# A change to a kernel

A Trainium2 kernel in raw Bass. Each change is traced through the code before it is run; then its result is given, and at the end why.

## The inputs

From the reference program:

~~~python
kernel_name = 'mk_adaln_d1_jaxref_r8_32c2e7'
~~~

The reference program's inputs, by name, type and shape:

~~~text
L0_attn_hidden_states: float32 [2, 1024, 256]
L0_attn_c_attn_w: float32 [256, 768]
L0_attn_c_attn_b: float32 [768]
L0_attn_c_proj_w: float32 [256, 256]
L0_attn_c_proj_b: float32 [256]
L0_attn_cam_gate: float32 [128]
L0_attn_cam_w0: float32 [1]
L0_attn_cam_w1: float32 [1]
L0_ffn_proj1: float32 [1024, 256]
L0_ffn_proj1_bias: float32 [1024]
L0_ffn_proj2: float32 [256, 1024]
L0_ffn_proj2_bias: float32 [256]
L0_ffn_gate_w: float32 [256, 8]
L0_c: float32 [2, 256]
L0_wmod: float32 [256, 1536]
~~~

## The kernel

This version passes the check below. Parts that the changes do not touch are left out, as marked.

~~~python
import concourse.bass as bass
from concourse import mybir
from contextlib import ExitStack
F32 = mybir.dt.float32
F32R = mybir.dt.float32r
ACT = mybir.ActivationFunctionType
ALU = mybir.AluOpType
AX = mybir.AxisListType
P = 128
B, S, E, H = 2, 1024, 256, 1024
DK = 128
EC, HC = E // P, H // P
T = S // P
HALF = 512
TH = HALF // P
QSCALE = 0.25
# ... lines 17 to 23 stand in the diff
    x_v = x.rearrange("b (t p) e -> p (b t) e", p=P)
    out_v = out.rearrange("b (t p) e -> p (b t) e", p=P)
    ctx = ExitStack()
    raw, raw_ffn = ExitStack(), ExitStack()
    with ctx:
        def sb(name, shape, dt=F32, scope=ctx):
            return scope.enter_context(nc.sbuf_tensor(name, shape, dt))
        def sem(name):
            return ctx.enter_context(nc.semaphore(name))
        x_all = sb("x_all", [P, B * T, E])
        ident = sb("ident", [P, P])
# ... lines 35 to 45 left out
        wqk_hi, wqk_lo = (sb(f"wqk_{n}", [P, EC, 2 * E], F32R) for n in ("hi", "lo"))
        wv_hi, wv_lo = (sb(f"wv_{n}", [P, EC, NV], F32R) for n in ("hi", "lo"))
        w1_hi, w1_lo = (sb(f"w1_{n}", [P, EC, H], F32R) for n in ("hi", "lo"))
        w2_hi, w2_lo = (sb(f"w2_{n}", [P, HC, E], F32R) for n in ("hi", "lo"))
# ... lines 50 to 52 left out
        rstd = sb("rstd", [P, T])
        xn = sb("xn", [P, TH, E])
        h32 = sb("h32", [P, 2, HALF])
# ... lines 56 to 65 stand in the diff
        with raw_ffn:
            w1_raw = sb("w1_raw", [P, EC, H], scope=raw_ffn)
            w2_raw = sb("w2_raw", [P, HC, E], scope=raw_ffn)
        ht_hi, ht_lo = (sb(f"ht_{n}", [P, EC, S], F32R) for n in ("hi", "lo"))
        with raw:
            wattn_raw = sb("wattn_raw", [P, EC, 3 * E], scope=raw)
            wvt_raw = sb("wvt_raw", [P, EC, E], scope=raw)
            wp_raw = sb("wp_raw", [P, EC, E], scope=raw)
# ... lines 74 to 78 left out
            wmod2_raw = sb("wmod2_raw", [P, EC, 4 * E], scope=raw)
        pt_hi, pt_lo = (sb(f"pt_{n}", [P, 2, T, 2 * P], F32R) for n in ("hi", "lo"))
        gt_hi, gt_lo = (a[:, :, :, :].rearrange("p a t n -> p (a t n)")
                        .rearrange("p (h n) -> p h n", n=HALF) for a in (pt_hi, pt_lo))
        s_ps = [ctx.enter_context(nc.psum_tensor(f"s_ps{i}", [P, 2 * HALF], F32)) for i in range(2)]
        t_ps = [ctx.enter_context(nc.psum_tensor(f"t_ps{i}", [P, HALF], F32)) for i in range(2)]
        a_ps = [ctx.enter_context(nc.psum_tensor(f"a_ps{i}", [P, HALF], F32)) for i in range(2)]
        def s_bank(k):
# ... lines 87 to 92 stand in the diff
        x_in = [sem(f"x_in{i}") for i in range(2 * B)]
        const_ready, ident_ready, bias_ready, lw_ready, exps_ready, plus1_ready, recip_ready, sct_ready, silu_ready, \
            mod1_psum, mod2_psum, mod_copied, mod_ready, gate_psum, gate_copied, gates_spread, gate_abs, gate_sign, gates_ready, \
            wvp_psum, row_psum, row_added, const_other, consts_ready, wqk_hi_ready, wqk_lo_ready, \
            wv_hi_ready, wv_lo_ready, wffn_hi, wffn_lo = (
                sem(n) for n in ("const_ready", "ident_ready", "bias_ready", "lw_ready", "exps_ready", "plus1_ready",
                                 "recip_ready", "sct_ready", "silu_ready", "mod1_psum", "mod2_psum", "mod_copied",
                                 "mod_ready", "gate_psum", "gate_copied", "gates_spread", "gate_abs", "gate_sign", "gates_ready",
# ... lines 101 to 103 left out
        def lsem(name, n):
            s = sem(name)
            per[s] = n
            return s
# ... lines 108 to 113 left out
        h32_ready = lsem("h32_ready", 8)
# ... lines 115 to 117 left out
        qk32_ready = lsem("qk32_ready", 8)
        qkhi_ready = lsem("qkhi_ready", 8)
        qklo_ready = lsem("qklo_ready", 8)
# ... lines 121 to 134 stand in the diff
        qphi_ready = lsem("qphi_ready", T // 2)
        qplo_ready = lsem("qplo_ready", T // 2)
        pv_psum = lsem("pv_psum", T)
# ... lines 138 to 149 left out
        def wait(eng, s, it, k):
            assert 1 <= k <= per[s]
            eng.wait_ge(s, it * per[s] + k)
        def mm3(o, st_hi, st_lo, mv_hi, mv_lo, first=True, last=True):
            nc.tensor.matmul(o, st_hi, mv_hi, start=first, stop=False)
            nc.tensor.matmul(o, st_hi, mv_lo, start=False, stop=False)
            return nc.tensor.matmul(o, st_lo, mv_hi, start=False, stop=last)
        def fillers(b, s):
# ... lines 158 to 170 stand in the diff
        T_JOBS = []
        for b in range(B):
            if b == 0:
                T_JOBS += [(0, "mod", 0)]
# ... lines 175 to 182 stand in the diff
            return t_ps[T_JOBS.index((b, kind, k)) % 2]
        def read_out(jobs, signals, job):
            n = jobs.index(job)
            if n < 2:
                return None
            b, kind, k = jobs[n - 2]
            s = signals[kind]
# ... lines 190 to 194 left out
        def add_result(eng, e, b, t):
# ... lines 196 to 198 left out
            e.tensor_tensor(xt, xt, o1[:, t % 2, :], ALU.add).then_inc(y_ready, 1)
# ... lines 200 to 202 left out
        def _(sp):
# ... lines 204 to 209 left out
            sp.dma_start(wmod1_raw[:, :, :], wm[:, :, 0:2 * E]).then_inc(wmod1_in, 16)
            sp.dma_start(wattn_raw[:, :, 0:2 * E], wa[:, :, 0:2 * E]).then_inc(wqk_in, 16)
# ... lines 212 to 214 left out
            sp.dma_start(wattn_raw[:, :, 2 * E:3 * E], wa[:, :, 2 * E:3 * E]).then_inc(wv_in, 16)
            sp.dma_start(wmod2_raw[:, :, :], wm[:, :, 2 * E:6 * E]).then_inc(wmod2_in, 16)
# ... lines 217 to 233 left out
        def _(pool):
            G = nc.gpsimd
            G.memset(ident[:, :], 0.0).then_inc(const_ready, 1)
            G.memset(minus_half[:, :], -0.5).then_inc(const_ready, 1)
            pool.wait_ge(const_ready, 2)
            G.affine_select(out=ident[:, :], in_=ident[:, :], compare_op=ALU.not_equal, fill=1.0,
                            base=0, pattern=[[-1, P]], channel_multiplier=1).then_inc(ident_ready, 1)
            def inv_std(b, n):
                h = slice((n % 2) * TH, (n % 2 + 1) * TH)
                wait(pool, ve_ready, b, n + 1)
                G.tensor_tensor(rstd[:, h], ve[:, h], minus_half[:, :], ALU.pow).then_inc(rstd_ready, 1)
            def divide_by_sum(b, u):
                wait(pool, rinv_ready, b, u + 1)
                G.tensor_scalar(prob[:, u % 3, :], prob[:, u % 3, :], rinv[:, u:u + 1], 1.0,
                                ALU.mult, ALU.mult).then_inc(pnorm_ready, 1)
            def split_ffn(n):
                src, hi, lo, arrived = (w1_raw, w1_hi, w1_lo, w1_in) if n < 4 else (w2_raw, w2_hi, w2_lo, w2_in)
                src, hi, lo = (a[:, :, :].rearrange("p c n -> p (c n)")[:, (n % 4) * HALF:(n % 4 + 1) * HALF]
                               for a in (src, hi, lo))
                pool.wait_ge(arrived, 16)
                G.tensor_scalar(hi, src, 1.0, 1.0, ALU.mult, ALU.mult).then_inc(wffn_hi, 1)
                pool.wait_ge(wffn_hi, n + 1)
                G.tensor_tensor(lo, src, f(hi), ALU.subtract).then_inc(wffn_lo, 1)
            def attn_const(b, t):
                pool.wait_ge(consts_ready, 1)
                wait(pool, xn_ready, b, 1 + t // TH)
                xt = x_all[:, b * T + t, :]
                G.tensor_tensor(xt, xt, consts[:, b, 0, :], ALU.add).then_inc(xc_ready, 1)
            def attn_residual(b, t):
                wait(pool, o1_ready, b, t + 1)
                wait(pool, xc_ready, b, t + 1)
                xt = x_all[:, b * T + t, :]
                G.tensor_tensor(xt, xt, o1[:, t % 2, :], ALU.add).then_inc(x2_ready, 1)
            def gelu_high(b, n):
                wait(pool, gelu_ready, b, n + 1)
                G.tensor_scalar(gt_hi[:, n % HC, :], f32s[:, n % 3, :], 1.0, 1.0, ALU.mult, ALU.mult)\
                    .then_inc(ghi_ready, 1)
            def ffn_const(b, t):
                wait(pool, xn_ready, b, 3 + t // TH)
# ... lines 273 to 296 stand in the diff
                    if n == 0:
                        attn_residual(b, 7)
                    if n == 2:
                        inv_std(b, 3)
# ... lines 301 to 313 left out
        def _(act):
            A = nc.scalar.activation
            act.wait_ge(cols_in, 16)
            A(exps[:, 0:EC * B], cols_sb[:, C_CT:C_CT + EC * B], ACT.Exp, scale=-1.0).then_inc(exps_ready, 1)
            act.wait_ge(lw_ready, 1)
            A(exps[:, EC * B:EC * B + 1], lw_arg[:, :], ACT.Exp, scale=-1.0).then_inc(exps_ready, 1)
            act.wait_ge(wqk_in, 16)
            A(wqk_hi[:, :, :], wattn_raw[:, :, 0:2 * E], ACT.Copy).then_inc(wqk_hi_ready, 1)
            def affine(b, r):
# ... lines 323 to 327 left out
                A(h32[:, r % 2, :], t_bank(b, "h", r)[:, :], ACT.Identity,
                  scale=modc[:, b, v + 2:v + 3], bias=modc[:, b, v:v + 1]).then_inc(h32_ready, 1)
            def qk_bias(b, j):
                m, h = QK_JOBS[j]
                wait(act, qk_psum, b, j + 1)
                if j >= 3:
                    wait(act, qklo_ready, b, j - 2)
                src = s_bank(j) if j < 4 else a_bank(b, "qk", j)[:, :]
                if m < 2:
                    a = A(f32s[:, j % 3, :], src, ACT.Identity, scale=QSCALE, bias=bq_scaled[:, m:m + 1])
                else:
                    a = A(f32s[:, j % 3, :], src, ACT.Identity, bias=cols_sb[:, C_BK + m - 2:C_BK + m - 1])
# ... lines 340 to 346 stand in the diff
                    if b == 0 and u == 0:
                        act.wait_ge(wv_lo_ready, 1)
                    A(pt_hi[:, (u // 2) % 2, 4 * g:4 * g + 4, (u % 2) * P:(u % 2 + 1) * P],
                      t_bank(b, "p", 2 * u + g)[:, :].rearrange("p (t n) -> p t n", n=P),
                      ACT.Copy).then_inc(pthi_ready, 1)
            def softmax_exp(b, u):
                wait(act, nmax_ready, b, u + 1)
                if u >= 3:
# ... lines 355 to 360 stand in the diff
                    wait(act, qplo_ready, b, p - 1)
                A(th[:, p % 2, :], a_bank(b, "ctx", p)[:, 0:2 * P], ACT.Tanh,
                  scale=cols_sb[:, C_GATE:C_GATE + 1], bias=gate_bias[:, :]).then_inc(tanh_ready, 1)
            def double_gates():
                act.wait_ge(gate_psum, 1)
                for g in range(B):
                    last = A(gates[own_half(g), g, :, :], a_bank(0, "gate", 0)[own_half(g), :]
                             .rearrange("p (v n) -> p v n", v=2), ACT.Copy, scale=2.0)
                last.then_inc(gate_copied, 1)
# ... lines 370 to 377 left out
            for b in range(B):
                if b == 0:
                    act.wait_ge(wv_in, 16)
                    A(wv_hi[:, :, 0:DK], wattn_raw[:, :, 2 * E:2 * E + DK], ACT.Copy)
                    act.wait_ge(wvp_psum, 1)
                    A(wv_hi[:, :, DK:NV], a_bank(0, "wvp", 0)[:, :].rearrange("p (c n) -> p c n", c=EC), ACT.Copy)\
                        .then_inc(wv_hi_ready, 1)
                    affine(0, 2)
                    affine(0, 3)
                for j in range(4):
# ... lines 388 to 409 stand in the diff
                    gelu(b, n)
                affine(b, 6)
# ... lines 412 to 421 left out
        def _(dve):
            V = nc.vector
            dve.wait_ge(cols_in, 16)
            V.tensor_scalar(lw_arg[:, :], cols_sb[:, C_W1:C_W1 + 1], DEPTH, cols_sb[:, C_W0:C_W0 + 1],
                            ALU.mult, ALU.add).then_inc(lw_ready, 1)
            V.tensor_scalar(bq_scaled[:, :], cols_sb[:, C_BQ:C_BQ + 2], QSCALE, None, ALU.mult)
            V.tensor_tensor(gate_bias[:, :], cols_sb[:, C_BVC:C_BVC + 1], cols_sb[:, C_GATE:C_GATE + 1], ALU.mult)
            V.tensor_copy(bvb[:, :, :], cols_sb[:, C_BV:C_BV + 2].rearrange("p (c a) -> p c a", a=1)
                          .to_broadcast([P, EC, P])).then_inc(bias_ready, 1)
            dve.wait_ge(exps_ready, 2)
            V.tensor_scalar(exps[:, :], exps[:, :], 1.0, None, ALU.add).then_inc(plus1_ready, 1)
            dve.wait_ge(plus1_ready, 1)
            V.reciprocal(exps[:, :], exps[:, :]).then_inc(recip_ready, 1)
# ... lines 435 to 439 left out
            V.tensor_copy(scb[:, :, :, :].rearrange("p c b n -> p (c b) n"),
                          sct[:, :, :].rearrange("p c b -> p (c b)").rearrange("p (m a) -> p m a", a=1)
                          .to_broadcast([P, EC * B, P // B])).then_inc(silu_ready, 1)
            def norm_stats(b, n):
# ... lines 444 to 446 left out
                for t in range(h * TH, (h + 1) * TH):
                    if n >= 2:
                        wait(dve, x2_ready, b, t + 1)
                    last = V.bn_stats(bst[:, t, :], x_all[:, b * T + t, :])
                last.then_inc(bst_ready, 1)
                wait(dve, bst_ready, b, n + 1)
                for t in range(h * TH, (h + 1) * TH):
                    last = V.bn_aggr(mv[:, t, :], bst[:, t, :])
                last.then_inc(mv_ready, 1)
# ... lines 456 to 458 left out
            def norm_apply(b, n):
                h = n % 2
                wait(dve, rstd_ready, b, n + 1)
                if n or b:
                    dve.wait_ge(ht_psum, b * 8 + 2 * n)
                for t in range(TH):
                    j = h * TH + t
                    last = V.tensor_scalar(xn[:, t, :], x_all[:, b * T + j, :], mv[:, j, 0:1], rstd[:, j:j + 1],
                                           ALU.subtract, ALU.mult)
                last.then_inc(xn_ready, 1)
            def h_split(b, r):
                h, c = (r // 2) % 2, r % 2
                wait(dve, h32_ready, b, r + 1)
# ... lines 472 to 474 left out
                V.tensor_copy(ht_hi[dst], h32[:, r % 2, :]).then_inc(hhi_ready, 1)
                wait(dve, hhi_ready, b, r + 1)
                V.tensor_tensor(ht_lo[dst], h32[:, r % 2, :], f(ht_hi[dst]), ALU.subtract).then_inc(hlo_ready, 1)
            def qk_split(b, j):
                m, h = QK_JOBS[j]
                hi, lo = (q_hi, q_lo) if m < 2 else (k_hi, k_lo)
                dst = (slice(None), m % 2, slice(h * HALF, (h + 1) * HALF))
                wait(dve, qk32_ready, b, j + 1)
                V.tensor_copy(hi[dst], f32s[:, j % 3, :]).then_inc(qkhi_ready, 1)
                wait(dve, qkhi_ready, b, j + 1)
# ... lines 485 to 491 stand in the diff
                t = th[:, p % 2, :]
                wait(dve, tanh_ready, b, p + 1)
                V.scalar_tensor_tensor(t, t, lw_scaled[:, :], f(q_lo[dst]), ALU.mult, ALU.add).then_inc(qcam_ready, 1)
                wait(dve, qcam_ready, b, 2 * p + 1)
                V.tensor_tensor(t, t, f(q_hi[dst]), ALU.add).then_inc(qcam_ready, 1)
                wait(dve, qcam_ready, b, 2 * p + 2)
                V.tensor_copy(q_hi[dst], t).then_inc(qphi_ready, 1)
                wait(dve, qphi_ready, b, p + 1)
                V.tensor_tensor(q_lo[dst], t, f(q_hi[dst]), ALU.subtract).then_inc(qplo_ready, 1)
            def prob_low(b, u):
                for g in range(2):
                    wait(dve, pthi_ready, b, 2 * u + g + 1)
                    dst = (slice(None), (u // 2) % 2, slice(4 * g, 4 * g + 4), slice((u % 2) * P, (u % 2 + 1) * P))
                    V.tensor_tensor(pt_lo[dst], t_bank(b, "p", 2 * u + g)[:, :].rearrange("p (t n) -> p t n", n=P),
                                    f(pt_hi[dst]), ALU.subtract).then_inc(ptlo_ready, 1)
            def row_max(b, u):
                wait(dve, s_psum, b, u + 1)
                V.tensor_reduce(nmax[:, u:u + 1], s_ps[u % 2][:, :], AX.X, ALU.max, negate=True).then_inc(nmax_ready, 1)
# ... lines 510 to 522 stand in the diff
                if i >= 2:
                    wait(dve, y_ready, b, i - 1)
                else:
                    wait(dve, x2_ready, b, T - 1 + i)
                V.tensor_tensor(o1[:, i % 2, :], a_bank(b, "f2", i)[:, 0:E], gates[:, b, 1, :], ALU.mult)\
# ... lines 528 to 532 left out
            def mod_columns(n):
                dve.wait_ge((mod1_psum, mod2_psum)[n], 1)
                V.tensor_copy(modc[:, :, 4 * n:4 * n + 4],
                              t_bank(0, "mod", n)[:, 0:8].rearrange("p (b v) -> p b v", b=B)).then_inc(mod_copied, 1)
                dve.wait_ge(mod_copied, n + 1)
                c = modc[:, :, 4 * n + 2:4 * n + 4]
                V.tensor_scalar(c, c, 1.0, None, ALU.add).then_inc(mod_ready, 1)
            def finish_gates():
# ... lines 541 to 543 left out
                V.scalar_tensor_tensor(tmp, g2, -1.0, g2, ALU.mult, ALU.max).then_inc(gate_abs, 1)
                dve.wait_ge(gate_abs, 1)
                V.tensor_scalar(g2, g2, 0.0, -0.5, ALU.is_ge, ALU.add).then_inc(gate_sign, 1)
                dve.wait_ge(gate_sign, 1)
                V.scalar_tensor_tensor(g2, tmp, 0.5, g2, ALU.max, ALU.mult).then_inc(gates_ready, 1)
            def finish_consts():
                dve.wait_ge(row_added, 1)
                dve.wait_ge(gates_ready, 1)
                V.tensor_tensor(consts[:, 1, :, :], consts[:, 0, :, :], gates[:, 1, :, :], ALU.mult).then_inc(const_other, 1)
                dve.wait_ge(const_other, 1)
                V.tensor_tensor(consts[:, 0, :, :], consts[:, 0, :, :], gates[:, 0, :, :], ALU.mult).then_inc(consts_ready, 1)
# ... lines 555 to 561 left out
            for b in range(B):
                if b == 0:
                    dve.wait_ge(wv_hi_ready, 1)
                    V.tensor_tensor(wv_lo[:, :, 0:DK], wattn_raw[:, :, 2 * E:2 * E + DK], f(wv_hi[:, :, 0:DK]), ALU.subtract)
                    V.tensor_tensor(wv_lo[:, :, DK:NV], a_bank(0, "wvp", 0)[:, :].rearrange("p (c n) -> p c n", c=EC),
                                    f(wv_hi[:, :, DK:NV]), ALU.subtract).then_inc(wv_lo_ready, 1)
                    h_split(0, 2)
                    h_split(0, 3)
                for j in range(4):
# ... lines 571 to 590 stand in the diff
                            if kind == "qk":
                                qk_split(b, k)
                            if kind == "ctx":
                                q_update(b, k)
                            if kind == "mod":
                                mod_columns(k)
                            if kind == "row":
                                dve.wait_ge(rows_in, 16)
# ... lines 599 to 612 stand in the diff
                    if n == 0:
                        norm_stats(b, 3)
                    if n == 3:
                        norm_apply(b, 3)
# ... lines 617 to 642 left out
        def _(pe):
            M = nc.tensor.matmul
# ... lines 645 to 647 left out
            def t_free(b, kind, k):
                if (w := read_out(T_JOBS, T_READ_OUT, (b, kind, k))) is not None:
                    pe.wait_ge(*w)
            def modulation(n):
# ... lines 652 to 655 left out
                for v in range(4):
                    w, col = (wmod1_raw, v * P) if n == 0 else (wmod2_raw, E + v * P)
                    for k in range(EC):
                        last = M(o[:, :, v], w[:, k, col:col + P], sct[:, k, :], start=k == 0, stop=k == EC - 1)
                last.then_inc((mod1_psum, mod2_psum)[n], 1)
            def gate_rows():
# ... lines 662 to 664 left out
                for v, col in enumerate((0, 3 * E)):
                    for k in range(EC):
                        last = M(a_bank(0, "gate", 0)[:, v * E:(v + 1) * E],
                                 scb[:, k, :, :].rearrange("p b n -> p (b n)"), wmod2_raw[:, k, col:col + E],
                                 start=k == 0, stop=k == EC - 1)
                last.then_inc(gate_psum, 1)
            def fold_projection():
# ... lines 672 to 674 left out
                for m in range(EC):
                    for k in range(EC):
                        last = M(o[:, m * E:(m + 1) * E], wvt_raw[:, k, m * P:(m + 1) * P], wp_raw[:, k, :],
                                 start=k == 0, stop=k == EC - 1)
                last.then_inc(wvp_psum, 1)
            def bias_row():
                pe.wait_ge(bias_ready, 1)
                a_free(0, "row", 0)
                for k in range(EC):
                    last = M(a_bank(0, "row", 0)[:, 0:E], bvb[:, k, :], wp_raw[:, k, :], start=k == 0, stop=k == EC - 1)
                last.then_inc(row_psum, 1)
            def h_transpose(b, r):
# ... lines 687 to 689 left out
                for t in range(TH):
                    last = nc.tensor.transpose(t_bank(b, "h", r)[:, t * P:(t + 1) * P], xn[:, t, c * P:(c + 1) * P],
                                               ident[:, :])
                last.then_inc(ht_psum, 1)
            def qk_project(b, j):
# ... lines 695 to 704 left out
                for k in range(EC):
                    last = mm3(o, wqk_hi[:, k, m * P:(m + 1) * P], wqk_lo[:, k, m * P:(m + 1) * P],
                               ht_hi[:, k, n], ht_lo[:, k, n], k == 0, k == EC - 1)
                last.then_inc(qk_psum, 1)
            def v_project(b, t):
# ... lines 710 to 712 left out
                for k in range(EC):
                    last = mm3(a_bank(b, "v", t)[:, 0:NV], ht_hi[:, k, n], ht_lo[:, k, n], wv_hi[:, k, :],
                               wv_lo[:, k, :], k == 0, k == EC - 1)
                last.then_inc(v_psum, 1)
            def scores(b, u):
                n = slice((u % T) * P, (u % T + 1) * P)
                if u == 0:
                    wait(pe, qklo_ready, b, 3)
                if u == 2:
                    wait(pe, qklo_ready, b, 4)
                if u == 1:
# ... lines 724 to 742 stand in the diff
                        c = (4 * g + t) * P
                        last = nc.tensor.transpose(t_bank(b, "p", 2 * u + g)[:, t * P:(t + 1) * P],
                                                   prob[:, u % 3, c:c + P], ident[:, :])
                    last.then_inc(t_psum, 1)
            def cam_context(b, p):
                if p == 0:
                    wait(pe, vlo_ready, b, T)
# ... lines 750 to 773 stand in the diff
                for k in range(EC):
                    last = mm3(s_bank(n % 4), w1_hi[:, k, c * P:(c + 1) * P], w1_lo[:, k, c * P:(c + 1) * P],
                               ht_hi[:, k, tokens], ht_lo[:, k, tokens], k == 0, k == EC - 1)
                last.then_inc(f1_psum, 1)
            def ffn_down(b, i):
                a_free(b, "f2", i)
                n = slice((i % TH) * P, (i % TH + 1) * P)
                for c in range(HC):
                    if i % TH == 0:
                        wait(pe, glo_ready, b, (i // TH) * HC + c + 1)
                    last = mm3(a_bank(b, "f2", i)[:, 0:E], gt_hi[:, c, n], gt_lo[:, c, n], w2_hi[:, c, :],
                               w2_lo[:, c, :], c == 0, c == HC - 1)
                last.then_inc(f2_psum, 1)
# ... lines 787 to 795 left out
            for b in range(B):
                for j in range(1 if b == 0 else 0, 4):
                    qk_project(b, j)
                    if b == 0 and j == 1:
# ... lines 800 to 811 stand in the diff
                            if kind == "qk":
                                qk_project(b, k)
                            if kind == "ctx":
                                cam_context(b, k)
                            if kind == "mod":
                                modulation(k)
                            if kind == "gate":
# ... lines 819 to 828 stand in the diff
                for n in range(HC):
                    ffn_up(b, n)
                h_transpose(b, 6)
# ... lines 832 to 857 left out
        np.broadcast_to(np.asarray(L0_attn_cam_w0), (P, 1)), np.broadcast_to(np.asarray(L0_attn_cam_w1), (P, 1))], axis=1)
# ... lines 859 to 877 left out
~~~

## The check

Each version is built for the chip and then run in the instruction-level simulator with its race detector on. The run must end, and the outputs must be finite and agree with the reference within bounds. A version can fail by a data race, a semaphore race, a deadlock, NaN or inf, wrong values, a read of memory that it has not written, or a refusal by the build. The simulator fills memory that was never written with NaN and refuses most reads of bytes that still belong to an earlier tile. The race detector takes semaphore waits and drains, with what follows from them, as order. Queue order serves between TensorE's matmuls and transposes, except in the row-tile case below; on another engine it does not order a compute instruction's write after an earlier compute instruction's read, whatever the distance. It also counts as data races, when nothing orders them, two engines on one PSUM bank and 32-partition quadrant, reads included; two matmuls from different row tiles of one tiling mode into one bank and quadrant; and two Pool instructions in which different Q7 cores both read or both write the same 16 partitions, the cores being counted from each operand's start partition. A wait on an engine's compute instruction covers its earlier compute instructions. Most reads of SBUF or PSUM bytes last written under another tensor's name are refused, padding included.

## Change 1, to the kernel above

~~~diff
--- before.py
+++ after.py
@@ -17,7 +17,9 @@
 EPS = 1e-5
 DEPTH = 0.5
 NV = DK + E
-UNITS = 2 * T
+NVS = NV + 2
+BLOCKS = T // 2
+QB = 2 * P
 C_CT, C_BQ, C_BK, C_BVC, C_BV, C_GATE, C_B1, C_W0, C_W1 = 0, 4, 6, 8, 9, 11, 12, 20, 21
 NCOLS = 22
 def adaln_block_kernel(nc, x, cols, wmod, w_attn, wv_t, wp, rows, w1_t, w2_t, out):
@@ -56,10 +58,13 @@
         f32s = sb("f32s", [P, 3, HALF])
         q_hi, q_lo = (sb(f"q_{n}", [P, EC, S], F32R) for n in ("hi", "lo"))
         k_hi, k_lo = (sb(f"k_{n}", [P, EC, S], F32R) for n in ("hi", "lo"))
-        v_hi, v_lo = (sb(f"v_{n}", [P, T, NV], F32R) for n in ("hi", "lo"))
-        nmax = sb("nmax", [P, UNITS])
-        rsum = sb("rsum", [P, UNITS])
-        rinv = sb("rinv", [P, UNITS])
+        v_hi = sb("v_hi", [P, T, NVS], F32R)
+        v_lo = sb("v_lo", [P, T, NV], F32R)
+        nmax = sb("nmax", [P, T])
+        nmax_st = sb("nmax_st", [P, 2, 2])
+        rsum = sb("rsum", [P, T])
+        rinv = sb("rinv", [P, T])
+        rinv_st = sb("rinv_st", [P, T])
         th = sb("th", [P, 2, 2 * P])
         o1 = sb("o1", [P, 2, E])
         prob = sb("prob", [P, 3, S])
@@ -87,6 +92,15 @@
             return s_ps[k // 2][:, (k % 2) * HALF:(k % 2 + 1) * HALF]
         def f(ap):
             return ap.bitcast(F32)
+        est = prob[:, 0:2, :].rearrange("p a n -> p (a n)")
+        def est_bank(j):
+            return est[:, j * HALF:(j + 1) * HALF]
+        def m2_of(i):
+            return f32s[:, i % 2, :]
+        def nmb_of(i):
+            return f32s[:, 2, (i % 2) * QB:(i % 2 + 1) * QB]
+        def pt_bank(a, i, j):
+            return a[:, i % 2, 2 * j:2 * j + 2, :].rearrange("p c n -> p (c n)")
         cols_in, wmod1_in, wmod2_in, wqk_in, wv_in, wvt_in, wp_in, rows_in, w1_in, w2_in = (
             sem(n) for n in ("cols_in", "wmod1_in", "wmod2_in", "wqk_in", "wv_in", "wvt_in", "wp_in", "rows_in",
                              "w1_in", "w2_in"))
@@ -121,14 +135,26 @@
         v_psum = lsem("v_psum", T)
         vhi_ready = lsem("vhi_ready", T)
         vlo_ready = lsem("vlo_ready", T)
-        s_psum = lsem("s_psum", UNITS)
-        nmax_ready = lsem("nmax_ready", UNITS)
-        exp_ready = lsem("exp_ready", UNITS)
-        rinv_ready = lsem("rinv_ready", UNITS)
+        s_psum = lsem("s_psum", T)
+        nmax_ready = lsem("nmax_ready", T)
+        exp_ready = lsem("exp_ready", T)
+        rinv_ready = lsem("rinv_ready", T)
         pnorm_ready = lsem("pnorm_ready", T)
-        t_psum = lsem("t_psum", 2 * UNITS)
-        pthi_ready = lsem("pthi_ready", 2 * UNITS)
-        ptlo_ready = lsem("ptlo_ready", 2 * UNITS)
+        t_psum = lsem("t_psum", 2 * T)
+        pthi_ready = lsem("pthi_ready", 2 * T)
+        ptlo_ready = lsem("ptlo_ready", 2 * T)
+        st_psum = lsem("st_psum", 4 * BLOCKS)
+        m2_copied = lsem("m2_copied", BLOCKS)
+        m2_ready = lsem("m2_ready", 3 * BLOCKS)
+        m2t_psum = lsem("m2t_psum", BLOCKS)
+        nmst_ready = lsem("nmst_ready", BLOCKS)
+        nmb_psum = lsem("nmb_psum", BLOCKS)
+        nmb_ready = lsem("nmb_ready", BLOCKS)
+        shift_ready = lsem("shift_ready", 4 * BLOCKS)
+        est_ready = lsem("est_ready", 4 * BLOCKS)
+        sthi_ready = lsem("sthi_ready", 4 * BLOCKS)
+        stlo_ready = lsem("stlo_ready", 4 * BLOCKS)
+        rinvst_ready = lsem("rinvst_ready", T)
         ctx_psum = lsem("ctx_psum", T // 2)
         tanh_ready = lsem("tanh_ready", T // 2)
         qcam_ready = lsem("qcam_ready", T)
@@ -158,13 +184,14 @@
             prep = {0: [("gate", 0)], 1: [("mod", 1)], 2: [("row", 0)]} if b == 0 else {}
             work = {0: [("v", 3)], 1: [("v", 4)], 2: [("v", 5)], 3: [("v", 6), ("qk", 4)], 4: [("v", 7), ("qk", 5)],
                     5: [("qk", 6)], 6: [("qk", 7)]}
-            late = {5 + 2 * p: [("ctx", p)] for p in range(T // 2)}
+            late = {5: [("ctx", 0)], 7: [("ctx", 1)]}
             return work.get(s, []) + prep.get(s, []) + late.get(s, [])
         A_JOBS = [(0, "wvp", 0)]
         for b in range(B):
             A_JOBS += [(b, "v", t) for t in range(3)]
-            for s in range(UNITS):
+            for s in range(T):
                 A_JOBS += [(b, *job) for job in fillers(b, s) if job[0] != "mod"]
+            A_JOBS += [(b, "ctx", 2), (b, "ctx", 3)]
             A_JOBS += [(b, "pv", i) for i in range(T)] + [(b, "f2", t) for t in range(T)]
         A_READ_OUT = {"v": vlo_ready, "qk": qk32_ready, "ctx": tanh_ready, "pv": o1_ready, "f2": t2_ready,
                       "wvp": wv_lo_ready, "gate": gate_copied, "row": row_added}
@@ -175,8 +202,10 @@
             T_JOBS += [(b, "h", r) for r in range(4)]
             if b == 0:
                 T_JOBS += [(0, "mod", 1)]
-            T_JOBS += [(b, "p", n) for n in range(2 * UNITS)] + [(b, "h", r) for r in range(4, 8)]
-        T_READ_OUT = {"h": h32_ready, "p": ptlo_ready, "mod": mod_copied}
+            T_JOBS += [(b, "p", n) for n in range(2 * T)]
+            T_JOBS += [(b, kind, i) for i in range(BLOCKS) for kind in ("m2t", "nmb")]
+            T_JOBS += [(b, "h", r) for r in range(4, 8)]
+        T_READ_OUT = {"h": h32_ready, "p": ptlo_ready, "mod": mod_copied, "m2t": nmst_ready, "nmb": nmb_ready}
         def a_bank(b, kind, k):
             return a_ps[A_JOBS.index((b, kind, k)) % 2]
         def t_bank(b, kind, k):
@@ -273,24 +302,26 @@
                 xt = x_all[:, b * T + t, :]
                 G.tensor_tensor(xt, xt, consts[:, b, 1, :], ALU.add).then_inc(x2c_ready, 1)
             inv_std(0, 0)
+            G.memset(f(v_hi[:, :, NV:NV + 1]), 1.0).then_inc(const_ready, 1)
+            G.memset(f(v_hi[:, :, NV + 1:NVS]), 0.0).then_inc(const_ready, 1)
             pool.wait_ge(wqk_hi_ready, 1)
             G.tensor_tensor(wqk_lo[:, :, :], wattn_raw[:, :, 0:2 * E], f(wqk_hi[:, :, :]), ALU.subtract)\
                 .then_inc(wqk_lo_ready, 1)
             inv_std(0, 1)
             for b in range(B):
-                for s in range(UNITS):
-                    if s < T:
-                        divide_by_sum(b, s)
-                    if b == 0 and s >= T:
-                        split_ffn(s - T)
-                    if s >= 10:
-                        attn_const(b, s - 10)
-                    if s >= 11:
-                        attn_residual(b, s - 11)
-                attn_const(b, 6)
-                inv_std(b, 2)
-                attn_residual(b, 5)
-                attn_const(b, 7)
+                for s in range(T):
+                    divide_by_sum(b, s)
+                for i in range(BLOCKS):
+                    if b == 0:
+                        split_ffn(2 * i)
+                        split_ffn(2 * i + 1)
+                    attn_const(b, 2 * i)
+                    attn_const(b, 2 * i + 1)
+                    if i:
+                        attn_residual(b, 2 * i - 2)
+                        attn_residual(b, 2 * i - 1)
+                    if i == 2:
+                        inv_std(b, 2)
                 attn_residual(b, 6)
                 for n in range(HC):
                     gelu_high(b, n)
@@ -340,7 +371,7 @@
                 a.then_inc(qk32_ready, 1)
             def v_high(b, t):
                 wait(act, v_psum, b, t + 1)
-                A(v_hi[:, t, :], a_bank(b, "v", t)[:, 0:NV], ACT.Copy).then_inc(vhi_ready, 1)
+                A(v_hi[:, t, 0:NV], a_bank(b, "v", t)[:, 0:NV], ACT.Copy).then_inc(vhi_ready, 1)
             def prob_high(b, u):
                 for g in range(2):
                     wait(act, t_psum, b, 2 * u + g + 1)
@@ -355,6 +386,22 @@
                     wait(act, t_psum, b, 2 * (u - 2))
                 A(prob[:, u % 3, :], s_ps[u % 2][:, :], ACT.Exp, bias=nmax[:, u:u + 1],
                   accum_out=rsum[:, u:u + 1]).then_inc(exp_ready, 1)
+            def copy_first_bank(b, i):
+                wait(act, st_psum, b, 4 * i + 1)
+                if b == 0 and i == 0:
+                    act.wait_ge(gates_ready, 1)
+                A(m2_of(i), s_bank(0), ACT.Copy).then_inc(m2_copied, 1)
+            def copy_shift(b, i):
+                wait(act, nmb_psum, b, i + 1)
+                A(nmb_of(i), t_bank(b, "nmb", i)[:, 0:QB], ACT.Copy).then_inc(nmb_ready, 1)
+            def exp_block(b, i):
+                for j in range(4):
+                    wait(act, shift_ready, b, 4 * i + j + 1)
+                    A(est_bank(j), est_bank(j), ACT.Exp).then_inc(est_ready, 1)
+                    if j == 0 and i >= 2:
+                        wait(act, pv_psum, b, 2 * (i - 1))
+                    wait(act, est_ready, b, 4 * i + j + 1)
+                    A(pt_bank(pt_hi, i, j), est_bank(j), ACT.Copy).then_inc(sthi_ready, 1)
             def cam_tanh(b, p):
                 wait(act, ctx_psum, b, p + 1)
                 if p >= 2:
@@ -388,22 +435,32 @@
                     qk_bias(b, j)
                     if j >= 1:
                         v_high(b, j - 1)
-                for s in range(UNITS + 2):
+                for s in range(T):
                     if s >= 2:
                         prob_high(b, s - 2)
                     if s < 2:
                         v_high(b, 3 + s)
-                    if s < UNITS:
-                        softmax_exp(b, s)
-                        for kind, k in fillers(b, s):
-                            if kind == "v" and s >= 2:
-                                v_high(b, k)
-                            if kind == "qk":
-                                qk_bias(b, k)
-                            if kind == "ctx":
-                                cam_tanh(b, k)
-                            if kind == "gate":
-                                double_gates()
+                    softmax_exp(b, s)
+                    for kind, k in fillers(b, s):
+                        if kind == "v" and s >= 2:
+                            v_high(b, k)
+                        if kind == "qk":
+                            qk_bias(b, k)
+                        if kind == "ctx":
+                            cam_tanh(b, k)
+                        if kind == "gate":
+                            double_gates()
+                prob_high(b, T - 2)
+                copy_first_bank(b, 0)
+                prob_high(b, T - 1)
+                copy_shift(b, 0)
+                cam_tanh(b, 2)
+                cam_tanh(b, 3)
+                for i in range(BLOCKS):
+                    if i:
+                        copy_first_bank(b, i)
+                        copy_shift(b, i)
+                    exp_block(b, i)
                 affine(b, 4)
                 affine(b, 5)
                 for n in range(HC):
@@ -485,7 +542,7 @@
                 V.tensor_tensor(lo[dst], f32s[:, j % 3, :], f(hi[dst]), ALU.subtract).then_inc(qklo_ready, 1)
             def v_low(b, t):
                 wait(dve, vhi_ready, b, t + 1)
-                V.tensor_tensor(v_lo[:, t, :], a_bank(b, "v", t)[:, 0:NV], f(v_hi[:, t, :]), ALU.subtract)\
+                V.tensor_tensor(v_lo[:, t, :], a_bank(b, "v", t)[:, 0:NV], f(v_hi[:, t, 0:NV]), ALU.subtract)\
                     .then_inc(vlo_ready, 1)
             def q_update(b, p):
                 dst = (slice(None), 0, slice(2 * P * p, 2 * P * (p + 1)))
@@ -510,13 +567,38 @@
             def row_recip(b, u):
                 wait(dve, exp_ready, b, u + 1)
                 V.reciprocal(rinv[:, u:u + 1], rsum[:, u:u + 1]).then_inc(rinv_ready, 1)
+            def block_max(b, i):
+                m2 = m2_of(i)
+                wait(dve, m2_copied, b, i + 1)
+                for j in range(1, 4):
+                    wait(dve, st_psum, b, 4 * i + j + 1)
+                    if j > 1:
+                        wait(dve, m2_ready, b, 3 * i + j - 1)
+                    V.tensor_tensor(m2, s_bank(j), m2, ALU.max).then_inc(m2_ready, 1)
+            def block_shift(b, i):
+                wait(dve, m2t_psum, b, i + 1)
+                V.tensor_reduce(nmax_st[:, i % 2, :], t_bank(b, "m2t", i)[:, :].rearrange("p (a n) -> p a n", n=QB),
+                                AX.X, ALU.max, negate=True).then_inc(nmst_ready, 1)
+            def block_subtract(b, i):
+                wait(dve, nmb_ready, b, i + 1)
+                nmb = nmb_of(i).rearrange("p (a n) -> p a n", a=1).to_broadcast([P, 2, QB])
+                for j in range(4):
+                    V.tensor_tensor(est_bank(j).rearrange("p (c n) -> p c n", n=QB),
+                                    s_bank(j).rearrange("p (c n) -> p c n", n=QB), nmb, ALU.add).then_inc(shift_ready, 1)
+            def block_low(b, i):
+                for j in range(4):
+                    wait(dve, sthi_ready, b, 4 * i + j + 1)
+                    V.tensor_tensor(pt_bank(pt_lo, i, j), est_bank(j), f(pt_bank(pt_hi, i, j)), ALU.subtract)\
+                        .then_inc(stlo_ready, 1)
             def attn_gated(b, i):
                 wait(dve, pv_psum, b, i + 1)
+                V.reciprocal(rinv_st[:, i:i + 1], a_bank(b, "pv", i)[:, E:E + 1]).then_inc(rinvst_ready, 1)
+                wait(dve, rinvst_ready, b, i + 1)
                 if i >= 2:
                     wait(dve, x2_ready, b, i - 1)
                 elif b:
                     wait(dve, y_ready, b - 1, T - 1 + i)
-                V.scalar_tensor_tensor(o1[:, i % 2, :], a_bank(b, "pv", i)[:, 0:E], rinv[:, T + i:T + i + 1],
+                V.scalar_tensor_tensor(o1[:, i % 2, :], a_bank(b, "pv", i)[:, 0:E], rinv_st[:, i:i + 1],
                                        gates[:, b, 0, :], ALU.mult, ALU.mult).then_inc(o1_ready, 1)
             def ffn_gated(b, i):
                 wait(dve, f2_psum, b, i + 1)
@@ -571,20 +653,14 @@
                     qk_split(b, j)
                     if j >= 1:
                         v_low(b, j - 1)
-                for s in range(UNITS + 2):
-                    if s < UNITS:
-                        row_max(b, s)
+                for s in range(T):
+                    row_max(b, s)
                     if s < 2:
                         v_low(b, 3 + s)
                     if s >= 2:
                         prob_low(b, s - 2)
-                    if s < UNITS:
-                        row_recip(b, s)
-                    if s == UNITS:
-                        norm_apply(b, 2)
-                    if s >= T + 3:
-                        attn_gated(b, s - T - 3)
-                    if s < UNITS:
+                    row_recip(b, s)
+                    if s < T:
                         for kind, k in fillers(b, s):
                             if kind == "v" and s >= 2:
                                 v_low(b, k)
@@ -599,14 +675,31 @@
                                 dve.wait_ge(row_psum, 1)
                                 V.tensor_tensor(consts[:, 0, 0, :], a_bank(0, "row", 0)[:, 0:E], consts[:, 0, 0, :],
                                                 ALU.add).then_inc(row_added, 1)
-                    if b == 0 and s == 8:
+                    if b == 0 and s == 4:
                         finish_gates()
-                    if b == 0 and s == 10:
+                    if b == 0 and s == 6:
                         finish_consts()
-                    if s == UNITS - 1:
+                prob_low(b, T - 2)
+                block_max(b, 0)
+                prob_low(b, T - 1)
+                block_shift(b, 0)
+                q_update(b, 2)
+                block_subtract(b, 0)
+                block_low(b, 0)
+                q_update(b, 3)
+                for i in range(1, BLOCKS):
+                    block_max(b, i)
+                    block_shift(b, i)
+                    attn_gated(b, 2 * i - 2)
+                    block_subtract(b, i)
+                    attn_gated(b, 2 * i - 1)
+                    if i == 3:
                         norm_stats(b, 2)
+                    block_low(b, i)
+                norm_apply(b, 2)
                 h_split(b, 4)
                 h_split(b, 5)
+                attn_gated(b, T - 2)
                 attn_gated(b, T - 1)
                 for n in range(HC):
                     gelu_low(b, n)
@@ -724,19 +817,44 @@
                     wait(pe, qk32_ready, b, 4)
                 if u >= 2:
                     wait(pe, exp_ready, b, u - 1)
-                if u == T:
-                    wait(pe, qklo_ready, b, 8)
-                if u >= T and u % 2 == 0:
-                    wait(pe, qplo_ready, b, (u - T) // 2 + 1)
-                chunks = 1 if u < T else EC
                 for g in range(2):
                     keys = slice(g * HALF, (g + 1) * HALF)
-                    for k in range(chunks):
-                        last = mm3(s_ps[u % 2][:, keys], q_hi[:, k, n], q_lo[:, k, n], k_hi[:, k, keys],
-                                   k_lo[:, k, keys], k == 0, k == chunks - 1)
+                    last = mm3(s_ps[u % 2][:, keys], q_hi[:, 0, n], q_lo[:, 0, n], k_hi[:, 0, keys],
+                               k_lo[:, 0, keys])
                 last.then_inc(s_psum, 1)
+            def key_scores(b, i):
+                wait(pe, qplo_ready, b, i + 1)
+                if i == 0:
+                    wait(pe, qklo_ready, b, 8)
+                n = slice(i * QB, (i + 1) * QB)
+                for j in range(4):
+                    if i == 0 and j % 2 == 0:
+                        wait(pe, exp_ready, b, T - 1 + j // 2)
+                    if i:
+                        wait(pe, shift_ready, b, 4 * (i - 1) + j + 1)
+                    for c in range(2):
+                        keys = slice((2 * j + c) * P, (2 * j + c + 1) * P)
+                        for k in range(EC):
+                            last = mm3(s_bank(j)[:, c * QB:(c + 1) * QB], k_hi[:, k, keys], k_lo[:, k, keys],
+                                       q_hi[:, k, n], q_lo[:, k, n], k == 0, k == EC - 1)
+                    last.then_inc(st_psum, 1)
+            def transpose_max(b, i):
+                wait(pe, m2_ready, b, 3 * i + 3)
+                t_free(b, "m2t", i)
+                for a in range(2):
+                    for c in range(2):
+                        last = nc.tensor.transpose(t_bank(b, "m2t", i)[:, (2 * a + c) * P:(2 * a + c + 1) * P],
+                                                   m2_of(i)[:, c * QB + a * P:c * QB + (a + 1) * P], ident[:, :])
+                last.then_inc(m2t_psum, 1)
+            def spread_max(b, i):
+                wait(pe, nmst_ready, b, i + 1)
+                t_free(b, "nmb", i)
+                for a in range(2):
+                    last = nc.tensor.transpose(t_bank(b, "nmb", i)[:, a * P:(a + 1) * P],
+                                               nmax_st[:, i % 2, a:a + 1].to_broadcast([P, P]), ident[:, :])
+                last.then_inc(nmb_psum, 1)
             def transpose_probs(b, u):
-                wait(pe, pnorm_ready if u < T else exp_ready, b, u + 1)
+                wait(pe, pnorm_ready, b, u + 1)
                 for g in range(2):
                     t_free(b, "p", 2 * u + g)
                     for t in range(4):
@@ -750,24 +868,36 @@
                 wait(pe, ptlo_ready, b, 4 * p + 4)
                 a_free(b, "ctx", p)
                 for t in range(T):
+                    if p == 2 and t == 3:
+                        spread_max(b, 0)
                     last = mm3(a_bank(b, "ctx", p)[:, 0:2 * P], v_hi[:, t, 0:DK], v_lo[:, t, 0:DK],
                                pt_hi[:, p % 2, t, :], pt_lo[:, p % 2, t, :], t == 0, t == T - 1)
                 last.then_inc(ctx_psum, 1)
             def attend(b, i):
-                u = T + i
-                wait(pe, ptlo_ready, b, 2 * u + 2)
+                n = slice((i % 2) * P, (i % 2 + 1) * P)
+                blk = i // 2
                 a_free(b, "pv", i)
-                n = slice((u % 2) * P, (u % 2 + 1) * P)
+                if i == 0:
+                    pe.wait_ge(const_ready, 4)
+                o = a_bank(b, "pv", i)
                 for t in range(T):
-                    last = mm3(a_bank(b, "pv", i)[:, 0:E], pt_hi[:, (u // 2) % 2, t, n], pt_lo[:, (u // 2) % 2, t, n],
-                               v_hi[:, t, DK:NV], v_lo[:, t, DK:NV], t == 0, t == T - 1)
+                    if i % 2 == 0 and t % 2 == 0:
+                        wait(pe, stlo_ready, b, 4 * blk + t // 2 + 1)
+                    if i % 2 == 0 and blk < BLOCKS - 1 and t == 3:
+                        transpose_max(b, blk + 1)
+                    if i % 2 == 0 and blk < BLOCKS - 1 and t == 7:
+                        spread_max(b, blk + 1)
+                    hi, lo = pt_hi[:, blk % 2, t, n], pt_lo[:, blk % 2, t, n]
+                    nc.tensor.matmul(o[:, 0:E + 2], hi, v_hi[:, t, DK:NVS], start=t == 0, stop=False)
+                    nc.tensor.matmul(o[:, 0:E], hi, v_lo[:, t, DK:NV], start=False, stop=False)
+                    last = nc.tensor.matmul(o[:, 0:E + 2], lo, v_hi[:, t, DK:NVS], start=False, stop=t == T - 1)
                 last.then_inc(pv_psum, 1)
             def ffn_up(b, n):
                 h, c = n // HC, n % HC
                 if c == 0:
                     wait(pe, hlo_ready, b, 6 + 2 * h)
                 if n < 4:
-                    wait(pe, exp_ready, b, UNITS - 1 + n // 2)
+                    wait(pe, shift_ready, b, 4 * (BLOCKS - 1) + n + 1)
                 else:
                     wait(pe, gelu_ready, b, n - 3)
                 tokens = slice(h * HALF, (h + 1) * HALF)
@@ -800,12 +930,11 @@
                         pe.wait_ge(wv_lo_ready, 1)
                     if j >= 1:
                         v_project(b, j - 1)
-                for s in range(UNITS + 2):
-                    if s < UNITS:
-                        scores(b, s)
+                for s in range(T):
+                    scores(b, s)
                     if s >= 2:
                         transpose_probs(b, s - 2)
-                    if s < UNITS:
+                    if s < T:
                         for kind, k in fillers(b, s):
                             if kind == "v":
                                 v_project(b, k)
@@ -819,10 +948,19 @@
                                 gate_rows()
                             if kind == "row":
                                 bias_row()
-                    if s >= T + 3:
-                        attend(b, s - T - 3)
+                transpose_probs(b, T - 2)
+                key_scores(b, 0)
+                transpose_probs(b, T - 1)
+                transpose_max(b, 0)
+                cam_context(b, 2)
+                cam_context(b, 3)
+                for i in range(1, BLOCKS):
+                    key_scores(b, i)
+                    attend(b, 2 * i - 2)
+                    attend(b, 2 * i - 1)
                 h_transpose(b, 4)
                 h_transpose(b, 5)
+                attend(b, T - 2)
                 attend(b, T - 1)
                 if b == 0:
                     pe.wait_ge(wffn_lo, 8)
~~~

### Trace

1. The hunks, in order:
 - Constants: UNITS goes; NVS=386, BLOCKS=4, QB=256 arrive.
 - Tiles: v_hi widens by 2 columns; nmax, rsum, rinv shrink; nmax_st and rinv_st are new.
 - Views: est lies over prob slots 0-1, m2 over f32s slots 0-1, nmb over f32s slot 2, pt_bank over pt.
 - Semaphores: twelve new ones, st_psum to rinvst_ready.
 - Job lists: ctx 2 and 3 follow the fillers; m2t/nmb alternate in T_JOBS.
 - Pool: two memsets, a new block loop, inv_std(b,2) moved to i==2.
 - ACT: copy_first_bank, copy_shift, exp_block.
 - DVE: block_max, block_shift, block_subtract, block_low; finish_gates moves to s==4.
 - PE: key_scores, transpose_max, spread_max, a new attend.
 - ffn_up waits on shift_ready.

2. Arithmetic. key_scores puts keys on partitions and 256 queries per half bank. `m2` is the maximum over four banks, so column c*256+q holds chunk parity c. transpose_max writes out block 2a+c from m2 columns c*256+a*128, so each reduced 256-run covers both parities of query half a. spread_max transposes a broadcast column, giving nmb[p,q] = -max[q]. pt_bank j is chunks 2j, 2j+1, matching `keys`. Column NV of v_hi is 1.0, so o[:, 256] is the row sum of hi plus lo. These values agree.

3. Score banks. Scores of u=6 and 7 use banks 0-1 and 2-3. key_scores(b,0) waits exp_ready 7 at j=0 and 8 at j=2; the limit is T=8. Later blocks wait shift_ready 4(i-1)+j+1. Bank 0 is also read by ACT in copy_first_bank; DVE waits m2_copied before m2 and therefore before the shifts. A second start=True in a bank clears bits only of a finished half, which does not accumulate again.

4. Does est overwrite live prob? block_subtract(b,0) waits nmb_ready, from spread_max(0), behind transpose_probs 6 and 7 on PE. For block i+1, DVE writes est_bank(j) after its own block_low(i) read, and queue order does not serve there. The chain is nmb_ready(i+2 counted from 1), nmb_psum, spread_max(i+1) at t==7 of attend(2i), after `wait(pe, stlo_ready, b, 4 * blk + t // 2 + 1)` at t=6, value 4i+4. That closes it with a semaphore.

5. pt slots. Block 0 writes slot 0, which ctx 2 reads; block 1 writes slot 1, which ctx 3 reads. ACT runs cam_tanh(2) and cam_tanh(3), waiting ctx_psum 3 and 4, first. Block 2 waits pv_psum 2 and block 3 waits 4. DVE follows through sthi_ready.

6. m2 and nmb in f32s. The last qk use of slots 0, 1, 2 is j=6, 7, 5. copy_first_bank waits st_psum, behind PE's qklo_ready 8. block_max steps wait m2_ready 3i+1 and 3i+2. Slot reuse after two blocks sits behind m2t_psum and nmb_psum of the block between. gelu(2) over nmb_of(3) comes after hlo_ready, a DVE signal later than all subtracts.

7. Transpose banks. m2t 0 needs p14's ptlo 15 and nmb 0 needs ptlo 16, both before block_shift on DVE. m2t 1 needs nmst 1; nmb 1 needs nmb_ready 1; h4 needs nmst 4; h5 needs nmb_ready 4. The list order equals PE order.

8. Is there a cycle? First trip: PE stops in cam_context(2) at t==3 for nmst 1; DVE reaches block_shift(0) after prob_low(7), needing only earlier PE work. ACT takes copy_shift(0), then tanh 2; DVE takes q_update(2), then the subtract. Middle: attend(0) at t==3 waits m2_ready 6; DVE reaches block_max(1) after q_update(3), and ACT's copy_first_bank(1) follows exp_block(0). attn_gated(0) comes after block_shift(1), so spread_max at t==7 is fed. exp_block(2) waits pv_psum 2, already possible. Last: inv_std(b,2) needs norm_stats(b,2), which needs x2_ready 4; Pool issued residuals 0 to 3 before it. attn_gated(6) needs x2_ready 5, residual 4 in Pool's i=3 trip. All of these advance.

9. pv bank: 258 fp32 columns fit one bank. const_ready 4 covers both memsets, and Pool's wait for 2 precedes their issue. The memsets write v_hi through an F32 view while PE reads it as F32R; 1.0 and 0.0 are exact. The Trainium skill does not say whether a build check minds that view. The reciprocal writes rinv_st, then DVE waits rinvst_ready before reading it.

10. The moved inv_std(b,2). w1_raw and w2_raw leave scope before ht_hi and ht_lo of equal size are made, so ht_lo can take w2_raw's bytes. The removed loop ran all eight splits before inv_std(b,2); now split_ffn(6) and (7) follow it. Could h_split(0,5), writing ht_lo flat 1024:1536, meet split_ffn(6) reading w2_raw 1024:1536? rstd_ready 3 no longer covers that split, and the printed `pe.wait_ge(wffn_lo, 8)` comes after h_transpose 4 and 5. The three lines inside h_split before its first write are left out; a wffn_lo wait there would close this. The printed lines leave it undecided.

11. finish_gates at s==4. Its `tmp` is defined in a left-out line; copy_first_bank's gates_ready wait hints at f32s. ACT's wait itself is satisfiable, since DVE finishes the gates without block work.

12. ffn_up n<4 waits shift_ready 13 to 16, the last reads of banks 0 to 3. In batch 1, ACT's writes of prob follow f1_psum, behind attend(6)'s stlo_ready 16. attn_gated keeps the o1 waits on x2_ready and y_ready.

13. The printed lines show no certain fault. The riskiest new access is the reuse of est, closed by the stlo_ready wait before spread_max. One possible data race rests on left-out lines: w2_raw against ht_lo. A pass is the likelier forecast, with a data race as the main alternative.

Verdict before the run: it passes the check (chance of passing: 62 in 100).

### Result

The version passed the check.

## Why change 1 passed

A near version deadlocked:

~~~text
DeadlockException: Deadlock detected!
simulate(): machine quiescent with 29 timeline(s) still parked — deadlock:
  core 0 I-1237: parked on SemWait { wait: SyncWait { sync_type: semaphore, id: 185, ant_name: Some("pv_psum"), wait_mode: sem_ge_imm, wait_value: Some(1), wait_reg: None }, receive_overhead_ns: 7 }
  core 0 I-165: parked on SemWait { wait: SyncWait { sync_type: semaphore, id: 186, ant_name: Some("o1_ready"), wait_mode: sem_ge_imm, wait_value: Some(1), wait_reg: None }, receive_overhead_ns: 8 }
[cut]
~~~

From that version to this one:

~~~diff
--- before.py
+++ after.py
@@ -690,6 +690,6 @@
                 for i in range(1, BLOCKS):
                     block_max(b, i)
+                    block_shift(b, i)
                     attn_gated(b, 2 * i - 2)
-                    block_shift(b, i)
                     block_subtract(b, i)
                     attn_gated(b, 2 * i - 1)
~~~

The place most easily broken is the DVE order around `attend`. `attend(b, 0)` carries `spread_max(b, blk + 1)` at t==7, and `spread_max` opens with `wait(pe, nmst_ready, b, i + 1)`, here value 2. Only `block_shift(b, 1)` on DVE raises that. `attn_gated(b, 0)` waits `pv_psum` 1, which `last.then_inc(pv_psum, 1)` raises only after t==7.

In this version `block_shift(b, i)` stands before `attn_gated(b, 2 * i - 2)`. It needs `m2t_psum` 2, from `transpose_max` at t==3 of the same `attend`, so PE is fed before DVE waits on it.

The near version had the two swapped. DVE then waited for `pv_psum` 1 while PE waited for `nmst_ready` 2 from a later DVE instruction. The message fits: I-1237 is parked on `pv_psum` 1, likely the reciprocal in `attn_gated(0, 0)`. I-165 is parked on `o1_ready` 1, likely Pool's `attn_residual(0, 0)`, a victim of the cycle. The PE wait is not in the printed part of the message.

The deciding rule is that each engine's stream is in order (the Trainium skill, PSUM — Partial Sum Buffer: VectorE's queue is strict FIFO, and TensorE's matmuls start and complete in program order), so a wait placed ahead of the instruction that feeds its own producer closes a cycle.

On a chip. No chip run of this version is shown, and a pass in the simulator leaves that open.

The trace in hindsight. Step 8 decided it: "attn_gated(0) comes after block_shift(1), so spread_max at t==7 is fed" is the order that the near version lacked. Its other counts recount: `m2_ready` 6 at t==3, and `x2_ready` 5 from residual 4 in Pool's i=3 trip.

Step 10 (`ht_lo` over `w2_raw` against the late `split_ffn(6)`) rested on left-out lines. The pass settles that the checker met no race there, without showing whether the bytes are disjoint or an unseen line orders them. It also settles step 9's doubt about the F32 view of `v_hi`: the build accepted it. Step 13 named est reuse as the riskiest access. The near run shows the DVE order to be a real risk too, which step 8 had closed.

To carry over. When a change nests one block's transposes inside another block's matmul loop, check that the engine feeding the nested waits issues that feeding work before it waits on the loop's final signal.
